# PSUM bank assignment for the gate-gathering matmuls between the routing stage and the expert FFN loop

A Trainium2 kernel in raw Bass, reviewed for correctness before it was run.

## The reference

~~~python
import numpy as np
import jax
import jax.numpy as jnp
def _softmax(x, axis=-1):
    return jax.nn.softmax(x, axis=axis)
def _gelu(x):
    return jax.nn.gelu(x, approximate=True)
def _silu(x):
    return jax.nn.silu(x)
def _sigmoid(x):
    return jax.nn.sigmoid(x)
def _layernorm(x, axis=-1, eps=1e-05):
    m = jnp.mean(x, axis=axis, keepdims=True)
    v = jnp.var(x, axis=axis, keepdims=True)
    return (x - m) / jnp.sqrt(v + eps)
def _scatter_add(tgt, idx, src, axis=0):
    return tgt.at[idx].add(src)
def _segment_sum(src, seg, n):
    return jax.ops.segment_sum(src, seg, n)
kernel_name = 'mk_xattn_ffn_d1_seqx_r4_236a9b'
def setup_inputs(seed: int=0):
    np.random.seed(seed)
    _w = jnp.asarray
    def _rec_inputs():
        import jax
        import jax.numpy as jnp
        _rk = jax.random.key(seed)
        x = -0.0002928 + 1 * jax.random.normal(jax.random.fold_in(_rk, 1), (2, 1024, 256), jnp.float32)
        _lenS = 1024 - jax.random.randint(jax.random.fold_in(_rk, 7), (2,), 0, max(1, 1024 // 4) + 1, jnp.int32)
        _lenS2 = 154 - jax.random.randint(jax.random.fold_in(_rk, 8), (2,), 0, max(1, 154 // 4) + 1, jnp.int32)
        _ctx_1024P = jax.random.normal(jax.random.fold_in(_rk, 11), (2, 16, 256), jnp.float32)
        _ctx_1024c = jax.random.dirichlet(jax.random.fold_in(_rk, 511), 0.3 * jnp.ones((16,), jnp.float32), (2, 154))
        _ctx_1024t = jnp.einsum('bsk,bkd->bsd', _ctx_1024c, _ctx_1024P)
        _ctx_1024t = _ctx_1024t * jax.lax.rsqrt(jnp.mean(jnp.square(_ctx_1024t)) + 1e-12) * 0.953939
        ctx_1024 = 0.000227908 + 0.99994 * (_ctx_1024t + 0.3 * jax.random.normal(jax.random.fold_in(_rk, 611), (2, 154, 256), jnp.float32))
        return (x, ctx_1024)
    x, ctx_1024 = _rec_inputs()
    def _L0_xattn_setup():
        import jax, jax.numpy as jnp
        import numpy as np
        HEADS = 16
        key = jax.random.key(seed)
        ks = jax.random.split(key, 6)
        b, n, m, dim = (2, 512, 128, 256)
        s = dim ** (-0.5)
        return {'x': jax.random.normal(ks[0], (b, n, dim), jnp.float32), 'mem': jax.random.normal(ks[1], (b, m, dim), jnp.float32), 'Wq': jax.random.normal(ks[2], (dim, dim), jnp.float32) * s, 'Wkv': jax.random.normal(ks[3], (dim, 2 * dim), jnp.float32) * s, 'Wout': jax.random.normal(ks[4], (dim, dim), jnp.float32) * s, 'bout': jnp.zeros((dim,), jnp.float32)}
    _L0_xattn_all = _L0_xattn_setup()
    _L0_xattn_in = {k: v for k, v in _L0_xattn_all.items() if k in ('Wq', 'Wkv', 'Wout', 'bout')}
    del _L0_xattn_all
    def _L0_ffn_setup():
        import jax, jax.numpy as jnp
        import numpy as np
        key = jax.random.key(seed)
        k0, k1, k2, k3 = jax.random.split(key, 4)
        B, S, D, F, E = (8, 512, 256, 512, 8)
        x = jax.random.normal(k0, (B, S, D), dtype=jnp.float32)
        Wg = jax.random.normal(k1, (D, E), dtype=jnp.float32) * 0.02
        W1 = jax.random.normal(k2, (E, D, F), dtype=jnp.float32) * 0.02
        W2 = jax.random.normal(k3, (E, F, D), dtype=jnp.float32) * 0.02
        return {'x': x, 'Wg': Wg, 'W1': W1, 'W2': W2}
    _L0_ffn_all = _L0_ffn_setup()
    _L0_ffn_in = {k: v for k, v in _L0_ffn_all.items() if k in ('Wg', 'W1', 'W2')}
    del _L0_ffn_all
    return {'x': x, 'ctx_1024': ctx_1024, 'L0_xattn_Wq': _L0_xattn_in['Wq'], 'L0_xattn_Wkv': _L0_xattn_in['Wkv'], 'L0_xattn_Wout': _L0_xattn_in['Wout'], 'L0_xattn_bout': _L0_xattn_in['bout'], 'L0_ffn_Wg': _L0_ffn_in['Wg'], 'L0_ffn_W1': _L0_ffn_in['W1'], 'L0_ffn_W2': _L0_ffn_in['W2']}
def reference(x, ctx_1024, L0_xattn_Wq, L0_xattn_Wkv, L0_xattn_Wout, L0_xattn_bout, L0_ffn_Wg, L0_ffn_W1, L0_ffn_W2):
    import jax
    import jax.numpy as jnp
    def _L0_xattn_ref(x, mem, Wq, Wkv, Wout, bout):
        import jax, jax.numpy as jnp
        import numpy as np
        HEADS = 16
        b, n, dim = x.shape
        h = HEADS
        d = dim // h
        scale = d ** (-0.5)
        mem_len = mem.shape[1]
        q = x @ Wq
        xc = jnp.concatenate((mem, x), axis=1)
        kv = xc @ Wkv
        k, v = jnp.split(kv, 2, axis=-1)
        def to_heads(t):
            bb, nn, _ = t.shape
            return t.reshape(bb, nn, h, d).transpose(0, 2, 1, 3)
        q, k, v = (to_heads(q), to_heads(k), to_heads(v))
        dots = jnp.einsum('bhid,bhjd->bhij', q, k) * scale
        j = dots.shape[-1]
        i_idx = jnp.arange(n)[:, None]
        j_idx = jnp.arange(j)[None, :]
        mask = j_idx > i_idx + mem_len
        dots = jnp.where(mask[None, None], -jnp.inf, dots)
        attn = jax.nn.softmax(dots, axis=-1)
        out = jnp.einsum('bhij,bhjd->bhid', attn, v)
        out = out.transpose(0, 2, 1, 3).reshape(b, n, dim)
        return out @ Wout + bout
    def _L0_ffn_ref(x, Wg, W1, W2):
        import jax, jax.numpy as jnp
        import numpy as np
        B, S, D = x.shape
        E = Wg.shape[1]
        T = B * S
        cap = max(1, T // E)
        xt = x.reshape(T, D)
        logits = xt @ Wg
        probs = jax.nn.softmax(logits, axis=-1)
        pT = probs.T
        _, top_idx = jax.lax.top_k(pT, cap)
        sel = jnp.zeros((E, T), dtype=bool).at[jnp.arange(E)[:, None], top_idx].set(True)
        masked = jnp.where(sel, pT, -jnp.inf)
        assigned = sel.any(axis=0)
        tok2exp = jnp.where(assigned, jnp.argmax(masked, axis=0), jnp.argmax(pT, axis=0))
        weights = jnp.take_along_axis(probs, tok2exp[:, None], axis=1)[:, 0]
        out = jnp.zeros_like(xt)
        for e in range(E):
            gate = jnp.where(tok2exp == e, weights, 0.0)
            h = jax.nn.gelu(xt @ W1[e], approximate=False) @ W2[e]
            out = out + gate[:, None] * h
        return out.reshape(B, S, D)
    x = x + _L0_xattn_ref(_layernorm(x, axis=-1), ctx_1024, L0_xattn_Wq, L0_xattn_Wkv, L0_xattn_Wout, L0_xattn_bout)
    x = x + _L0_ffn_ref(_layernorm(x, axis=-1), L0_ffn_Wg, L0_ffn_W1, L0_ffn_W2)
    return x
_drawn_inputs = setup_inputs
def setup_inputs(seed=0):
    import zlib
    import numpy as np
    out = dict(_drawn_inputs(seed))
    spreads = {'L0_xattn_bout': (0.0, 0.1)}
    factors = {'L0_ffn_Wg': 4.095, 'L0_ffn_W1': 3.907, 'L0_ffn_W2': 3.83}
    for name, (base, spread) in spreads.items():
        noise = np.random.default_rng([zlib.crc32(name.encode()), seed]).standard_normal(out[name].shape)
        drawn = base * np.exp(spread * noise) if base else spread * noise
        out[name] = jnp.asarray(drawn.astype(out[name].dtype))
    for name, factor in factors.items():
        out[name] = (out[name] * factor).astype(out[name].dtype)
    return out
~~~

## The kernel before

This version failed with a data race:

~~~text
PsumBankConflict: PSUM bank conflict (core 0): PE WRITE(ps) and the earlier DVE READ(ps) both use PSUM bank 7, partitions 0-31, and nothing orders them: the earlier instruction is DVE instruction #677 and engine PE is only synchronized with DVE instructions through #674. Two engines may not access one 2048-byte PSUM bank within the same 32-partition quadrant at the same time, reads included and whether or not their bytes overlap (here partitions 0-127 on DVE and 0-127 on PE): the bank is one single-ported RAM per partition and the hardware does not arbitrate. On trn2 the NEFF runs to completion and NRT reports TRAINIUM_NC_ERROR_TYPE_PSUM_COLLISION (NRT_EXEC_COMPLETED_WITH_ERR, code 1004), a colliding read can return corrupted data and a colliding Activation or DVE write is mostly dropped; measured for every pairing of a PE write, an Activation read or write and a DVE read or write in one block, clean across quadrants and across banks. Order the two with a semaphore wait, or put them on different banks. (neuron-cc's scheduler fences such pairs, in a pass concourse does not run; Tile serializes the accesses to each PSUM bank.)
[cut]
~~~

Parts that the change does not touch are left out, as marked.

~~~python
from contextlib import ExitStack
import concourse.bass as bass
from concourse import mybir
F32 = mybir.dt.float32
BF16 = mybir.dt.bfloat16
I32 = mybir.dt.int32
U32 = mybir.dt.uint32
U16 = mybir.dt.uint16
ALU = mybir.AluOpType
ACT = mybir.ActivationFunctionType
AX = mybir.AxisListType
P = 128
NB = 2
S = 1024
M = 154
D = 256
KT = D // P
H = 16
HD = D // H
NG = 4
GH = H // NG
J = M + S
JT = -(-J // P)
JP = JT * P
QT = S // P
T = NB * S
TT = T // P
E = 8
F = 512
FT = F // P
CAP = T // E
NS = (T + E * (P - 1)) // P + 1
SCALE = float(HD) ** -0.5
EPS = 1e-5
NPROD = 6
QPART = [0, 0, 1, 1, 0, 2]
KPART = [0, 1, 0, 1, 2, 0]
NPIECES = 10
NREM = 3
NSQ = 6
XW = 2 * D
RING = 4
NST = 3
NS = -(-NS // RING) * RING
NS_MOST = (T // P + E // 2) // RING * RING
NOWHERE = 1 << 20
KROWS = NPROD * HD
SROWS = KROWS + 2
VC = 32
SAFE = 70.0
NEG = -1.0e30
def first_query(t):
    return max(0, t * P - M)
STEP_TILES = [[0], [5, 6], [4, 7], [3, 8, 9], [1], [2]]
assert sorted(sum(STEP_TILES, [])) == list(range(JT))
STEPS = []
# ... lines 57 to 63 left out
NSTEP = len(STEPS)
# ... lines 65 to 72 left out
NPIECE = sum(len(max_pieces(qt)) for qt in range(QT))
# ... lines 74 to 84 left out
VALUE_PIECES = [halves(sorted(((t, a, z, c0 - q0) for (t, q0, c0) in step for (a, z) in split_at_bank(q0, S)),
                              key=lambda p: -p[1])) for step in STEPS]
LAST = NB * NG - 1
def xattn_ffn(nc, x, ctx, Wq, Wkv, Wout, bout, Wg, W1, W2, out, rows_d, qd, kd, sums_d, recs_d, force_shift=False):
    es = ExitStack()
    with es:
        def sb(name, shape, dt=F32):
            return es.enter_context(nc.sbuf_tensor(name, shape, dt))
        def sem(name):
            return es.enter_context(nc.semaphore(name))
# ... lines 95 to 98 left out
        VN = NB * JT * D
        v_all = wts[:, E * KT * F + E * FT * D - VN:].rearrange("p (b t n) -> p b t n", b=NB, t=JT)
        E_EARLY = (E * FT * D - VN) // (FT * D)
# ... lines 102 to 167 left out
        ps = es.enter_context(nc.psum_tensor("ps", [P, 4096], F32))
# ... lines 169 to 288 left out
        JOBS = jobs_of(0) + jobs_of(1)
        NBK = 8
# ... lines 291 to 294 left out
        QK = [n for n, j in enumerate(JOBS) if j[0] in "qk"]
        TR = [n for n, j in enumerate(JOBS) if j[0] in "tc"]
        VJ = [n for n, j in enumerate(JOBS) if j[0] == "v"]
        PER_HALF = 5
        PER_B = PER_HALF * KT
# ... lines 300 to 306 left out
        def work(n):
# ... lines 308 to 310 left out
            return a
        of_tile = work(TT * NS // 2).bitcast(BF16).rearrange("p (t n) -> p t n", t=TT)
        tile_v = work(TT * NS // 2).bitcast(BF16).rearrange("p (t n) -> p t n", t=TT)
        row_v = work(TT * NS // 2).bitcast(BF16).rearrange("p (t n) -> p t n", t=TT)
        gate_v = work(TT * 3 * NS // 2).bitcast(BF16).rearrange("p (t c n) -> p t c n", t=TT, c=3)
        in_tile = [work(P // 2).bitcast(BF16) for _ in range(TT)]
        xT_sb = [work(D) for _ in range(2)]
        hT_sb = [work(F) for _ in range(2)]
        y_sb = [work(D) for _ in range(RING)]
        xs_sb = [work(XW) for _ in range(RING)]
        WTILES = [0, 2, 4, 6, 12, 14, 8, 10]
        WBANK = [0, 1, 2, 3, 5, 2, 4, 3]
        BACK = [1, 6]
        FLIPPED = [0, 6, 5, 2, 0, 6, 4, 3]
        NXT = 3
        HC = GH * HD
# ... lines 327 to 330 left out
        TE = TT * E
# ... lines 332 to 359 left out
        r_base = rwork(1, 1)
        r_exp = rwork(1, NS)
        r_nt = rwork(1, E)
        r_end = rwork(1, E)
# ... lines 364 to 368 left out
        r_gs = rwork(1, TT * 3 // 2).bitcast(BF16).rearrange("p (t c) -> p t c", t=TT)
        r_mark = rwork(1, NS)
        r_tilev = rwork(1, TT // 2).bitcast(BF16)
        fcol_n = rwork(2, P // 2).bitcast(BF16)
        r_tx = rwork(2, NS * E)
        lower_e = rwork(2, P // 2).bitcast(BF16)
        ident_2 = rwork(2, P // 2).bitcast(BF16)
        slot_tok = sb("slot_tok", [P, NS], U32)
        slot_gate = sb("slot_gate", [P, NS])
        more = sb("more", [P, 1], I32)
        take_ix = [sb(f"take_ix{i}", [P, 1], U32) for i in range(RING)]
        give_ix = [sb(f"give_ix{i}", [P, 1], U32) for i in range(RING)]
        zero1 = sb("zero1", [P, 1], U32)
        r_texp = sb("r_texp", [P, NS], I32)
        LOW = 14
        TOP = LOW + 1
        SHIFTS = [list(range(14, -1, -2)), list(range(LOW - 2, -1, -2))]
        STEPS_OF = [[float(1 << (sh + TOP)) for sh in SHIFTS[0]], [float(1 << sh) for sh in SHIFTS[1]]]
        ROUNDS = len(SHIFTS[0]) + len(SHIFTS[1])
        TO_TILES = float(1 << 30)
        APART = 4096.0
# ... lines 390 to 409 left out
        def _(sp):
# ... lines 411 to 433 left out
            def stage(pa, b, m, products=range(NPROD)):
                for c in products:
                    for st, src, part, w in ((q_st, qd, QPART, S), (k_st, kd, KPART, J)):
                        sp.dma_start(st[pa][c:KROWS:NPROD, :, 0:w],
                                     src[bass.ds(b, 1), bass.ds(m, 1), part[c], GH * HD * pa:GH * HD * (pa + 1), :]
                                     .rearrange("b m (r d) n -> d (b m r) n", d=HD)).then_inc(qk_in[pa], 16)
            def weights(es, which, dst, src, landed, k):
# ... lines 441 to 519 left out
            with sp.If(fl > 0):
                for u in range(RING):
                    sp.wait_ge(sent[u], 16 * (NS // RING))
        @blk.gpsimd
        def _(pool):
# ... lines 525 to 621 left out
            with pool.If(fl > 0):
                with pool.Fori(NS_MOST // RING, NS // RING) as it:
                    for u in range(RING):
                        take(u, it * RING + u, it * (2 * RING) + u + 1)
# ... lines 626 to 629 left out
        def _(act):
# ... lines 631 to 784 left out
            with act.If(fl > 0):
                with act.Fori(NS_MOST // RING, NS // RING) as it:
                    ffn_w(0, it * RING)
                    ffn_x(0, it * RING)
                    tiles(it * RING, True)
        @blk.tensor
        def _(pe):
# ... lines 792 to 930 left out
                for i in range(2):
                    at = (t % QT + i) * P
                    for k in range(KT):
                        last = nc.tensor.matmul(bank(WBANK[n])[:, i * D:(i + 1) * D], pk[:, b, k, at:at + P], wout_sb[:, k, :],
                                                start=(k == 0), stop=(k == KT - 1))
                last.then_inc(wo_ready, 1)
            pe.wait_ge(exp_done, 2 * NG * NSTEP * GH + NST - 2)
            pe.wait_ge(scaled, NG)
            pe.wait_ge(w2_small, 32)
            wout(0)
            wout(1)
            for half in range(2):
                values(1, NSTEP - 1, 2 * NG - 1, half)
            def xt2(n, tiles):
                for i, t in enumerate(tiles):
                    src = (xn2a if t < QT else xn2b)[:, t % QT, :]
                    for k in range(KT):
                        last = nc.tensor.transpose(bank(FLIPPED[n])[:, (i * KT + k) * P:(i * KT + k + 1) * P],
                                                   src[:, k * P:(k + 1) * P], ident[:, :])
                last.then_inc(xt2_ready, 1)
            def logits(n, tiles):
                pe.wait_ge(xt2_done, n + 1)
                for i, t in enumerate(tiles):
                    for k in range(KT):
                        last = nc.tensor.matmul(bank(7)[:, t * E:(t + 1) * E],
                                                xt2_sb[:, n % NXT, (i * KT + k) * P:(i * KT + k + 1) * P], wg_sb[:, k, :],
                                                start=(k == 0), stop=(k == KT - 1))
                    last.then_inc(lg_ready, 1)
            def flip(n, half):
                pe.wait_ge(last_raw, n + 1)
                for i in range(4):
                    at = (4 * half + i) * P
                    last = nc.tensor.transpose(bank(4 + half)[:, i * P:(i + 1) * P], raw[:, at:at + P], ident[:, :])
                last.then_inc(flip_ready, 1)
            def back(n, half):
                pe.wait_ge(on_done, n + 1)
                for i in range(4):
                    last = nc.tensor.transpose(bank(BACK[half])[:, i * P:(i + 1) * P], on_sb[:, half, i * HC:(i + 2) * HC], ident[:, :])
                last.then_inc(back_ready, 1)
            pe.wait_ge(exp_done, 2 * NG * NSTEP * GH + NST - 1)
            wout(2)
            wout(3)
            pe.wait_ge(exp_done, 2 * NG * NSTEP * GH + NST)
            flip(0, 1)
            flip(1, 0)
            back(0, 1)
            pe.wait_ge(x1_done, 2)
            back(1, 0)
            pe.wait_ge(scaled, 2 * NG - 1)
            pe.wait_ge(back_done, 1)
            wout(4)
            pe.wait_ge(x1_done, 3)
            wout(5)
            pe.wait_ge(back_done, 2)
            wout(6)
            pe.wait_ge(x1_done, 4)
            wout(7)
            order = [(0, 1), (2, 3), (4, 5), (6, 7), (8, 9), (12, 13), (10, 11), (14, 15)]
            for n, tiles in enumerate(order):
                if tiles[0] < QT:
                    pe.wait_ge(xn2s_done, tiles[1] + 1)
                elif tiles[0] >= 12:
                    pe.wait_ge(xn2s_done, QT + tiles[1] - 11)
                else:
                    pe.wait_ge(xn2_done, tiles[1] - 7)
                if n == 2:
                    pe.wait_ge(x1_done, 5)
                elif n == 3:
                    pe.wait_ge(x1_done, 6)
                elif n == 6:
                    pe.wait_ge(x1_done, 7)
                elif n == 7:
                    pe.wait_ge(x1_done, 8)
                elif n >= 4:
                    pe.wait_ge(xt2_done, n - 3)
                xt2(n, tiles)
                if n >= 1:
                    logits(n - 1, order[n - 1])
            logits(7, order[7])
            def keep_running(n):
                for _ in range(n):
                    nc.tensor.matmul(bank(4)[:, 0:P], ones_b[:, :], same_e[:, :], start=True, stop=True)
            pe.wait_ge(probs_done, 1)
            nc.tensor.transpose(bank(0)[:, 0:P], r_probs, ident[:, :]).then_inc(pt_ready, 1)
            for i in range(ROUNDS):
                at = bank(1 + i % 2)[:, 0:3]
                nc.tensor.matmul(at, ones_b[:, :], offset_b[:, 0:3], start=True, stop=False, skip_group_check=True)
                pe.wait_ge(cnt_done, i + 1)
                nc.tensor.matmul(at[:, 0:2], same_e[:, :], cnt_d[:, 0:2], start=False, stop=True, skip_group_check=True)
                pe.wait_ge(acnt_done, i + 1)
                nc.tensor.matmul(at[:, 2:3], same_h[:, :], cnt_a[:, 0:1], start=False, stop=True,
                                 skip_group_check=True).then_inc(tot_ready, 1)
            at = bank(5)[:, 0:1]
            nc.tensor.matmul(at, ones_b[:, :], offset_b[:, 3:4], start=True, stop=False, skip_group_check=True)
            pe.wait_ge(acnt_done, ROUNDS + 1)
            nc.tensor.matmul(at, same_h[:, :], lt_n[:, 0:1], start=False, stop=False, skip_group_check=True)
            pe.wait_ge(cnt_done, ROUNDS + 1)
            nc.tensor.matmul(at, same_h[:, :], eq_n[:, 0:1], start=False, stop=False, skip_group_check=True)
            nc.tensor.matmul(at, prev_e[:, :], eq_n[:, 0:1], start=False, stop=True, skip_group_check=True).then_inc(tot_ready, 1)
            pe.wait_ge(sel_done, 1)
            nc.tensor.matmul(bank(6)[:, 0:P], r_sel, ident_2, start=True, stop=True).then_inc(selT_ready, 1)
            pe.wait_ge(ind_done, 1)
            nc.tensor.matmul(bank(2)[:, 0:P], r_ind[:, TT:], ones_b[:, :], start=True, stop=True).then_inc(tot_there, 1)
            rank = bank(1)[:, 0:TE]
            nc.tensor.matmul(rank, before[:, :], r_ind[:, TT:], start=True, stop=False, skip_group_check=True)
            nc.tensor.matmul(rank, unbefore, r_ind[:, 0:TE], start=False, stop=False, skip_group_check=True)
            pe.wait_ge(tot_done, 1)
            nc.tensor.matmul(bank(0)[:, 0:1], same_s[:, :], r_tot[:, 0:1], start=True, stop=True)
            nc.tensor.matmul(bank(0)[:, E:2 * E], r_tot, same_s[:, 0:TE:TT], start=True, stop=True).then_inc(n_ready, 1)
            nc.tensor.matmul(rank, r_tot, prev_s, start=False, stop=False, skip_group_check=True)
            pe.wait_ge(size_done, 1)
            nc.tensor.matmul(rank, r_size, lower_e, start=False, stop=True, skip_group_check=True).then_inc(rank_ready, 1)
            keep_running(20)
            pe.wait_ge(tile_v_done, 1)
            for t in range(TT):
                pe.wait_ge(tile_made, t + 1)
                if t == 0:
                    pe.wait_ge(row_v_done, 1)
                nc.tensor.matmul(bank(3)[:, 0:NS], in_tile[t], tile_v[:, t, :], start=(t == 0), stop=False, skip_group_check=True)
                last = nc.tensor.matmul(bank(3)[:, 0:NS], in_tile[t], row_v[:, t, :], start=False, stop=(t == TT - 1),
                                        skip_group_check=True)
            last.then_inc(slots_ready, 1)
            keep_running(40)
            pe.wait_ge(gate_v_done, 1)
            for t in range(TT):
                last = nc.tensor.matmul(bank(7)[:, 0:3 * NS], in_tile[t], gate_v[:, t, :, :].rearrange("p c n -> p (c n)"),
                                        start=(t == 0), stop=(t == TT - 1))
            last.then_inc(gates_ready, 1)
            def ffn_xt(u, k, nth):
                pa = u % 2
                pe.wait_ge(xs_in[u], nth)
                pe.wait_ge(fx_done, k + 1)
                for kk in range(KT):
                    last = nc.tensor.transpose(bank(pa)[:, kk * P:(kk + 1) * P], xs_sb[u][:, kk * P:(kk + 1) * P], ident[:, :])
                last.then_inc(fx_ready, 1)
            def ffn_w1(pa, k):
                pe.wait_ge(fw_done, k + 1)
                pe.wait_ge(fx_done, k + 1 + 2)
                pe.wait_ge(fg_done, k + 1)
                for c in range(FT):
                    for kk in range(KT):
                        last = nc.tensor.matmul(bank(2 + pa)[:, c * P:(c + 1) * P],
                                                w1c_sb[pa][:, kk * F + c * P:kk * F + (c + 1) * P],
                                                xT_sb[pa][:, kk * P:(kk + 1) * P], start=(kk == 0), stop=(kk == KT - 1))
                last.then_inc(fh_ready, 1)
            def ffn_w2(pa, k):
                e = pe.value_load(r_texp[0:1, bass.ds(k, 1)], min_val=0, max_val=E - 1)
                pe.wait_ge(fg_done, k + 1 + 2)
                pe.wait_ge(fy_done, k + 1)
                for kk in range(FT):
                    last = nc.tensor.matmul(bank(6 + pa)[:, 0:D], hT_sb[pa][:, kk * P:(kk + 1) * P],
                                            w2_sb[:, bass.ds(e * (FT * D) + kk * D, D)], start=(kk == 0), stop=(kk == FT - 1))
                last.then_inc(fy_ready, 1)
            keep_running(20)
            pe.wait_ge(w2_in, 16 * E)
            pe.wait_ge(texp_done, 2)
            def first(k, nth):
                ffn_xt(0, k, nth)
                ffn_w1(0, k)
                ffn_xt(1, k + 1, nth)
            def tiles(k, nth, last):
                for u in range(RING):
                    if u + 1 < RING or not last:
                        ffn_w1((u + 1) % 2, k + u + 1)
                    if u + 2 < RING or not last:
                        ffn_xt((u + 2) % RING, k + u + 2, nth if u + 2 < RING else nth + 16)
                    ffn_w2(u % 2, k + u)
            first(0, 16)
            with pe.Fori(0, NS_MOST // RING - 1) as it:
                tiles(it * RING, it * 16 + 16, False)
            tiles(NS_MOST - RING, 16 * (NS_MOST // RING), True)
            fl = pe.value_load(more[0:1, 0:1], min_val=0, max_val=1)
            with pe.If(fl > 0):
                with pe.Fori(NS_MOST // RING, NS // RING) as it:
                    first(it * RING, it * 16 + 16)
                    tiles(it * RING, it * 16 + 16, True)
        @blk.vector
        def _(v):
            steps = [0]
            def seq(ins):
                steps[0] += 1
                ins.then_inc(dve_step, 1)
                v.wait_ge(dve_step, steps[0])
            v.sem_inc(fy_done, 2)
            for pa in range(2):
                v.sem_inc(mx_done[pa], 2)
            nc.vector.memset(xcT[:, :, :, J:JP], 0.0).then_inc(pad_done, 1)
            def statistics(t, src):
                seq(nc.vector.bn_stats(stats[:, t, :], src))
                nc.vector.bn_aggr(mv[:, t, :], stats[:, t, :]).then_inc(dve_step, 1)
                steps[0] += 1
            def variances(c, done):
                v.wait_ge(dve_step, steps[0])
                nc.vector.tensor_scalar_add(ve[:, 4 * c:4 * c + 4], mv[:, 4 * c:4 * c + 4, 1], EPS).then_inc(done, 1)
            def refine(c, rooted):
                a, w = rstd[:, 4 * c:4 * c + 4], nt1[:, 4 * c:4 * c + 4]
                v.wait_ge(rooted, c + 1)
                seq(nc.vector.reciprocal(a, a))
                seq(nc.vector.tensor_tensor(w, a, a, ALU.mult))
                seq(nc.vector.tensor_tensor(w, w, ve[:, 4 * c:4 * c + 4], ALU.mult))
                seq(nc.vector.tensor_scalar(w, w, -0.5, 1.5, ALU.mult, ALU.add))
                seq(nc.vector.tensor_tensor(a, a, w, ALU.mult))
            def scale_rows(tiles, src, dst, done):
                for t in tiles:
                    nc.vector.tensor_scalar(dst(t), src(t), mv[:, t, 0:1], rstd[:, t:t + 1],
                                            ALU.subtract, ALU.mult).then_inc(done, 1)
            def normalise(c, rooted, src, dst, done):
                refine(c, rooted)
                scale_rows(range(4 * c, 4 * c + 4), src, dst, done)
            def stats_of(c):
                v.wait_ge(x_in[c], 16)
                for t in range(4 * c, 4 * c + 4):
                    nc.vector.bn_stats(stats[:, t, :], xres[:, t, :]).then_inc(dve_step, 1)
                    steps[0] += 1
            def means_of(c):
                v.wait_ge(dve_step, steps[0])
                for t in range(4 * c, 4 * c + 4):
                    nc.vector.bn_aggr(mv[:, t, :], stats[:, t, :]).then_inc(dve_step, 1)
                    steps[0] += 1
                variances(c, ve_done)
            def stats_in(c):
                stats_of(c)
                means_of(c)
            def scales_of(c):
                refine(c, sqrt_done)
            def rows_of(c, half):
                scale_rows(range(4 * c + 2 * half, 4 * c + 2 * half + 2), lambda t: xres[:, t, :], lambda t: xn[:, t, :], xn_done)
            def rows_in(c):
                scales_of(c)
                rows_of(c, 0)
                rows_of(c, 1)
            stats_in(0)
            rows_in(0)
            stats_in(1)
            rows_in(1)
            def indices(op, val):
                if op is None:
                    seq(nc.vector.tensor_copy(fcol[:, :], icol))
                    seq(nc.vector.tensor_copy(frow[:, 0:1], irow[:, :]))
                else:
                    seq(nc.vector.tensor_scalar(ic2, icol, val, None, op))
                    seq(nc.vector.tensor_scalar(ir2[:, :], irow[:, :], val, None, op))
                    seq(nc.vector.tensor_copy(fcol[:, :], ic2))
                    seq(nc.vector.tensor_copy(frow[:, 0:1], ir2[:, :]))
            def head_constants():
                v.wait_ge(iota_made, 3)
                v.wait_ge(ident_made, 2)
                nc.vector.tensor_copy(ident_b[:, :], ident[:, :]).then_inc(pad_done, 1)
                indices(ALU.logical_shift_right, 4)
                nc.vector.tensor_scalar(heads[:, :], fcol[:, :], frow[:, 0:1], None, ALU.is_equal).then_inc(heads_made, 1)
                v.wait_ge(heads_made, 1)
# ... lines 1182 to 1362 left out
            x1_pair(4)
            x1_pair(5)
            refine2(0, 0, QT, True)
            x1_pair(6)
            x1_pair(7)
            for n in range(4, 8):
                stats2(n)
            means2(QT, QT)
            refine2(1, QT, QT, True)
            scale_rows(range(8, 12), lambda t: xres[:, t, :], lambda t: xn2b[:, t - QT, :], xn2_done)
            seq(nc.vector.tensor_tensor(lower_e, before[:, :], prev_e[:, :], ALU.subtract))
            seq(nc.vector.tensor_scalar(lower_e, lower_e, 1.0 / TT, None, ALU.mult))
            seq(nc.vector.tensor_scalar(ident_2, ident_b[:, :], 2.0, None, ALU.mult))
            seq(nc.vector.memset(r_one, 1.0))
            kp3 = r_keep.rearrange("p (t e) -> p t e", e=E)
            seq(nc.vector.memset(r_keep, 1.0))
            seq(nc.vector.memset(kp3[:, :, 0:1], 0.0))
            seq(nc.vector.memset(r_ind[:, 0:TT], 0.0))
            seq(nc.vector.tensor_scalar(fcol_n, fcol[:, :], -1.0, None, ALU.mult))
            seq(nc.vector.tensor_scalar(r_mark, fcol[:, 0:NS], float(P), TO_TILES, ALU.mult, ALU.add))
            seq(nc.vector.tensor_scalar(r_tilev, fcol[:, 0:TT], float(P), float(T), ALU.mult, ALU.subtract))
            v.wait_ge(lg_ready, TT)
            lg = bank(7)[:, 0:TE].rearrange("p (t e) -> p t e", e=E)
            pr = r_probs.rearrange("p (e t) -> p t e", e=E)
            seq(nc.vector.reduce_max(r_max, lg, AX.X))
            nc.vector.tensor_tensor(pr, lg, r_max[:, :, None].broadcast_to([P, TT, E]), ALU.subtract).then_inc(lsub_done, 1)
            v.wait_ge(lexp_done, 1)
            seq(nc.vector.reduce_sum(r_max, pr, AX.X))
            seq(nc.vector.reciprocal(r_max, r_max))
            nc.vector.scalar_tensor_tensor(pr, pr, 0.5, r_max[:, :, None].broadcast_to([P, TT, E]),
                                           ALU.mult, ALU.mult).then_inc(probs_done, 1)
            v.wait_ge(pt_ready, 1)
            bits = bank(0)[:, 0:P].bitcast(I32)
            seq(nc.vector.tensor_scalar(r_int, bits, LOW, TOP, ALU.logical_shift_right, ALU.logical_shift_left))
            nc.vector.tensor_copy(r_key[0], r_int).then_inc(cand_made, 1)
            v.wait_ge(cand_made, 1)
            i = 0
            for half, shifts in enumerate(SHIFTS):
                c = start_c[:, half, :]
                if half == 1:
                    nc.vector.scalar_tensor_tensor(r_key[1], r_key[0], cand[:, 0:1], r_low, ALU.subtract, ALU.add).then_inc(cand_made, 1)
                    v.wait_ge(cand_made, i + 1)
                for n, w in enumerate(STEPS_OF[half]):
                    for j in range(1, 3):
                        last = nc.vector.tensor_scalar(r_junk[j], r_key[half], c[:, j:j + 1], 0.0, ALU.is_ge, ALU.add,
                                                       accum_out=cnt_d[:, j - 1:j])
                    last.then_inc(cnt_done, 1)
                    if i == 0:
                        seq(nc.vector.tensor_scalar(r_int, bits, (1 << LOW) - 1, None, ALU.bitwise_and))
                        seq(nc.vector.tensor_scalar(r_low, r_int, 1.0 - float(1 << LOW), None, ALU.add))
                    more_bits = n + 1 < len(shifts)
                    if more_bits:
                        seq(nc.vector.tensor_scalar(nxt[:, :], digit[:, i + 1, :], c[:, 0:1], None, ALU.add))
                    else:
                        seq(nc.vector.tensor_scalar(nxt[:, 0:1], c[:, 0:1], 0.5 * half, None, ALU.add))
                    v.wait_ge(tot_ready, i + 1)
                    seq(nc.vector.tensor_scalar(ndig[:, 0:3], bank(1 + i % 2)[:, 0:3], float(CAP) - 0.5, 0.0, ALU.is_ge, ALU.add,
                                                accum_out=ndig[:, 3:4]))
                    k = 4 if more_bits else 1
                    moved = nc.vector.scalar_tensor_tensor(cand[:, 0:k], ndig[:, 3:4].broadcast_to([P, k]), w, nxt[:, 0:k],
                                                           ALU.mult, ALU.add)
                    if more_bits or half == 1:
                        moved.then_inc(cand_made, 1)
                        v.wait_ge(cand_made, i + 2)
                    else:
                        seq(moved)
                    c = cand
                    i += 1
            thr = cand[:, 0:1]
            nc.vector.tensor_scalar(r_eq, r_key[1], thr, 0.0, ALU.is_equal, ALU.add, accum_out=eq_n[:, 0:1]).then_inc(cnt_done, 1)
            v.wait_ge(cnt_done, ROUNDS + 1)
            seq(nc.vector.tensor_tensor_scan(r_scan, r_one, r_eq, 0.0, ALU.mult, ALU.add))
            v.wait_ge(acnt_done, ROUNDS + 1)
            seq(nc.vector.scalar_tensor_tensor(r_order, r_side, APART, r_scan, ALU.mult, ALU.add))
            v.wait_ge(tot_ready, ROUNDS + 1)
            nc.vector.tensor_scalar(r_sel, r_order, bank(5)[:, 0:1], float(CAP), ALU.add, ALU.is_le).then_inc(sel_done, 1)
            v.wait_ge(selT_ready, 1)
            held3 = r_held.rearrange("p (t e) -> p t e", e=E)
            peak3 = r_peak.rearrange("p (t e) -> p t e", e=E)
            t3 = r_tmp.rearrange("p (e t) -> p t e", e=E)
            seq(nc.vector.tensor_tensor(held3.bitcast(I32), bank(6)[:, 0:P].rearrange("p (e t) -> p t e", e=E).bitcast(I32), pr.bitcast(I32),
                                        ALU.bitwise_or))
            seq(nc.vector.tensor_tensor_scan(r_peak, r_keep, r_held, 0.0, ALU.mult, ALU.max))
            nc.vector.tensor_tensor(r_ind3[:, 1:, :].rearrange("p e t -> p t e"), peak3,
                                    peak3[:, :, E - 1:E].broadcast_to([P, TT, E]), ALU.is_equal).then_inc(ind_done, 1)
            v.wait_ge(ind_done, 1)
            seq(nc.vector.tensor_tensor(r_hot, r_ind[:, TT:], r_ind[:, 0:TE], ALU.subtract))
            v.wait_ge(tot_there, 1)
            nc.vector.tensor_copy(r_tot, bank(2)[:, 0:P]).then_inc(tot_done, 1)
            v.wait_ge(tot_done, 1)
            seq(nc.vector.tensor_scalar(r_gint, peak3[:, :, E - 1].bitcast(I32), (1 << 30) - 1, None, ALU.bitwise_and))
            v.wait_ge(n_ready, 1)
            seq(nc.vector.tensor_scalar(r_base, bank(0)[:, 0:1], P / 2 - 0.5, TO_TILES, ALU.add, ALU.add))
            nc.vector.tensor_scalar(r_size, zeros_b[:, :], r_base, TO_TILES, ALU.add, ALU.subtract).then_inc(size_done, 1)
            v.wait_ge(size_done, 1)
            seq(nc.vector.tensor_scalar(r_nt, bank(0)[:, E:2 * E], P / 2 - 0.5, TO_TILES, ALU.add, ALU.add))
            v.wait_ge(rank_ready, 1)
            seq(nc.vector.tensor_tensor(r_tmp, bank(1)[:, 0:TE], r_hot, ALU.mult))
            seq(nc.vector.reduce_sum(r_pos, t3, AX.X))
            seq(nc.vector.tensor_scalar(r_up, r_pos, -(P / 2 - 0.5), TO_TILES, ALU.add, ALU.add))
            nc.vector.tensor_tensor(of_tile, r_up[:, :, None].broadcast_to([P, TT, NS]), r_mark[:, None, :].broadcast_to([P, TT, NS]),
                                    ALU.is_equal).then_inc(of_tile_done, 1)
            seq(nc.vector.scalar_tensor_tensor(r_lo, r_up, TO_TILES, r_pos, ALU.subtract, ALU.subtract))
            v.wait_ge(of_tile_done, 1)
            nc.vector.tensor_tensor(tile_v, of_tile, r_tilev[:, :, None].broadcast_to([P, TT, NS]), ALU.mult).then_inc(tile_v_done, 1)
            for t in range(TT):
                nc.vector.tensor_scalar(in_tile[t], fcol_n, r_lo[:, t:t + 1], None, ALU.is_equal).then_inc(tile_made, 1)
            seq(nc.vector.tensor_scalar(r_nt, r_nt, TO_TILES, 1.0 / P, ALU.subtract, ALU.mult))
            seq(nc.vector.tensor_tensor_scan(r_end, r_one[:, 0:E], r_nt, 0.0, ALU.mult, ALU.add))
            v.wait_ge(slots_ready, 1)
            nc.vector.tensor_scalar(slot_tok[:, :], bank(3)[:, 0:NS], float(T), None, ALU.add).then_inc(idx_done, 1)
            tx = r_tx.rearrange("p (j e) -> p j e", e=E)
            seq(nc.vector.tensor_tensor(tx, r_end[:, None, :].broadcast_to([P, NS, E]),
                                        fcol[:, 0:NS, None].broadcast_to([P, NS, E]), ALU.is_le))
            seq(nc.vector.reduce_sum(r_exp, tx, AX.X))
            nc.vector.tensor_scalar(r_texp[:, :], r_exp, float(E - 1), None, ALU.min).then_inc(texp_done, 1)
            nc.vector.tensor_scalar(more[:, :], r_end[:, E - 1:E], float(NS_MOST), None, ALU.is_gt).then_inc(texp_done, 1)
            gate = r_gint.bitcast(F32)
            seq(nc.vector.tensor_copy(r_gs[:, :, 0], gate))
            seq(nc.vector.tensor_tensor(r_gate, gate, r_gs[:, :, 0], ALU.subtract))
            seq(nc.vector.tensor_copy(r_gs[:, :, 1], r_gate))
            seq(nc.vector.tensor_tensor(r_gs[:, :, 2], r_gate, r_gs[:, :, 1], ALU.subtract))
            nc.vector.tensor_tensor(gate_v, of_tile[:, :, None, :].broadcast_to([P, TT, 3, NS]),
                                    r_gs[:, :, :, None].broadcast_to([P, TT, 3, NS]), ALU.mult).then_inc(gate_v_done, 1)
            v.wait_ge(gates_ready, 1)
            seq(nc.vector.tensor_scalar(slot_gate[:, :], bank(7)[:, 0:NS], 2.0, None, ALU.mult))
            for part in range(1, 3):
                seq(nc.vector.scalar_tensor_tensor(slot_gate[:, :], bank(7)[:, part * NS:(part + 1) * NS], 2.0, slot_gate[:, :],
                                                   ALU.mult, ALU.add))
            def ffn_y(u, k, nth, left):
                v.wait_ge(fy_ready, k + 1 + 2)
                v.wait_ge(xs_in[u], nth)
                if left is not None:
                    v.wait_ge(sent[u], left)
                nc.vector.scalar_tensor_tensor(y_sb[u], bank(6 + u % 2)[:, 0:D], slot_gate[:, bass.ds(k, 1)], xs_sb[u][:, D:XW],
                                               ALU.mult, ALU.add).then_inc(fy_done, 1)
            for u in range(RING):
                ffn_y(u, u, 16, None)
            with v.Fori(1, NS_MOST // RING) as it:
                for u in range(RING):
                    ffn_y(u, it * RING + u, it * 16 + 16, it * 16)
            v.wait_ge(texp_done, 2)
            fl = v.value_load(more[0:1, 0:1], min_val=0, max_val=1)
            with v.If(fl > 0):
                with v.Fori(NS_MOST // RING, NS // RING) as it:
                    for u in range(RING):
                        ffn_y(u, it * RING + u, it * 16 + 16, it * 16)
_INS = ["x", "ctx_1024", "L0_xattn_Wq", "L0_xattn_Wkv", "L0_xattn_Wout", "L0_xattn_bout",
        "L0_ffn_Wg", "L0_ffn_W1", "L0_ffn_W2"]
_OUTS = [((NB, S, D), "float32")]
_SCRATCH = [("token_rows", (T, XW), F32),
            ("q_cut", (NB, KT, 3, P, S), BF16),
            ("k_cut", (NB, KT, 3, P, J), BF16),
            ("sums", (NB * NG, GH, S), F32),
            ("reciprocals", (NB * NG, GH, S), F32)]
def kernel(**inputs):
    import numpy as _np
    import concourse.bacc as _bacc
    from concourse.bass_utils import run_bass_kernel_spmd as _run
    nc = _bacc.Bacc("TRN2", target_bir_lowering=False, num_devices=1)
    arrays, args = {}, []
    for name in _INS:
        a = _np.ascontiguousarray(inputs[name])
        arrays[f"in_{name}"] = a
        args.append(nc.dram_tensor(f"in_{name}", a.shape, mybir.dt.from_np(a.dtype), kind="ExternalInput").ap())
    for i, (shape, dtype) in enumerate(_OUTS):
        args.append(nc.dram_tensor(f"out_{i}", shape, mybir.dt.from_np(_np.dtype(dtype)), kind="ExternalOutput").ap())
    for name, shape, dtype in _SCRATCH:
        args.append(nc.dram_tensor(name, shape, dtype, kind="Internal").ap())
    xattn_ffn(nc, *args)
    r = _run(nc, [arrays], core_ids=[0])
    return r.results[0]["out_0"]
~~~

## The change

The gates of all 2048 tokens are moved to their slots by accumulating one-hot matmuls over 16 token tiles. The vector engine then combines the three bf16 parts into `slot_gate`. The change puts this product in PSUM bank 5, which the expert loop does not use, so the tensor engine can start the expert FFN while the vector engine is still reading the gates. The columns, the accumulation and the semaphores stay as they were.

~~~diff
--- before.py
+++ after.py
@@ -1052,9 +1052,9 @@
             last.then_inc(slots_ready, 1)
             keep_running(40)
             pe.wait_ge(gate_v_done, 1)
             for t in range(TT):
-                last = nc.tensor.matmul(bank(7)[:, 0:3 * NS], in_tile[t], gate_v[:, t, :, :].rearrange("p c n -> p (c n)"),
+                last = nc.tensor.matmul(bank(5)[:, 0:3 * NS], in_tile[t], gate_v[:, t, :, :].rearrange("p c n -> p (c n)"),
                                         start=(t == 0), stop=(t == TT - 1))
             last.then_inc(gates_ready, 1)
             def ffn_xt(u, k, nth):
                 pa = u % 2
@@ -1484,11 +1484,11 @@
             seq(nc.vector.tensor_tensor(r_gs[:, :, 2], r_gate, r_gs[:, :, 1], ALU.subtract))
             nc.vector.tensor_tensor(gate_v, of_tile[:, :, None, :].broadcast_to([P, TT, 3, NS]),
                                     r_gs[:, :, :, None].broadcast_to([P, TT, 3, NS]), ALU.mult).then_inc(gate_v_done, 1)
             v.wait_ge(gates_ready, 1)
-            seq(nc.vector.tensor_scalar(slot_gate[:, :], bank(7)[:, 0:NS], 2.0, None, ALU.mult))
+            seq(nc.vector.tensor_scalar(slot_gate[:, :], bank(5)[:, 0:NS], 2.0, None, ALU.mult))
             for part in range(1, 3):
-                seq(nc.vector.scalar_tensor_tensor(slot_gate[:, :], bank(7)[:, part * NS:(part + 1) * NS], 2.0, slot_gate[:, :],
+                seq(nc.vector.scalar_tensor_tensor(slot_gate[:, :], bank(5)[:, part * NS:(part + 1) * NS], 2.0, slot_gate[:, :],
                                                    ALU.mult, ALU.add))
             def ffn_y(u, k, nth, left):
                 v.wait_ge(fy_ready, k + 1 + 2)
                 v.wait_ge(xs_in[u], nth)
~~~

## The check

The check is the build for the chip, then a run in the instruction-level simulator with its race detector on. The run must end, and the outputs must be finite and agree with the reference within bounds. The ways it can end:

A. it passes
B. a data race: two accesses to the same memory (SBUF, PSUM or DRAM) that nothing orders, a PSUM bank conflict among them
C. a semaphore race: a wait that different increments can meet, or an increment or clear that is not ordered with a wait and can change what the wait sees
D. deadlock or hang: instructions wait on each other for ever, whether the build finds the cycle, the simulator stops, or the run times out
E. NaN or inf turns up in an output or on the way
F. wrong values: finite, but they differ from the reference by more than the check allows
G. a read of memory that was never written or still holds another tile's data, or an access out of bounds
H. the build refuses the kernel: no space, an operand or instruction that the hardware rules do not allow, or a check of the builder such as low-precision accumulation
I. the chip stops the program with an error

## The review, before the run

**The earlier conflict.** Of the DVE signals the PE takes before the FFN, `gate_v_done` is on the latest DVE instruction. After it, the DVE issues three reads of the gate product: one `tensor_scalar` and two `scalar_tensor_tensor`. If `gate_v` is #674, those reads are #675 to #677, which matches the report exactly.

The conflicting PE write is `ffn_w2(1, 1)` into `bank(6 + pa)`, which is bank 7. Its guard `pe.wait_ge(fy_done, k + 1)` asks for 2, and `v.sem_inc(fy_done, 2)` grants that at the start. Nothing therefore ordered the write after read #677.

**Bank 5 before the gates.**
- Flip, `wout(4)` and `xt2(2, ...)` all use bank 5. The PE has since waited for `x1_done` at 8, and `logits(7, ...)` for `xt2_done` at 8.
- The selection offset goes into `bank(5)[:, 0:1]`. Its DVE reader produces `r_sel`, which precedes `sel_done`. The PE waits for that, and later for `gate_v_done`, so the new write follows the read.
- The offset group ended with `stop=True`. The gate group opens with `start=(t == 0)`, and no other group is open in the bank.

**Bank 5 after the gates.** `ffn_xt` uses banks 0 and 1, `ffn_w1` banks 2 and 3, and `ffn_w2` banks 6 and 7. `keep_running` uses bank 4. The PE never writes bank 5 again, including inside the `If`, so the three reads need no release semaphore. The reads themselves follow `v.wait_ge(gates_ready, 1)`.

**Other first uses in the FFN.**
- Bank 7: its last DVE reads are now the logits reads, before `lsub_done` and far before `gate_v_done`.
- Bank 6: the `r_held` read precedes `ind_done`.
- Bank 0: `r_base` and `r_nt` are read before `tile_v_done`. Bank 1: `r_tmp` is read before it too.
- Bank 2: `r_tot` is copied before `tot_done`. Bank 3: `slot_tok` is computed before `gate_v_done`.

**Loop counts.** NS is 24 and NS_MOST is 20. `ffn_w2` for tile k needs `fy_done` at k+1. With two initial credits that means `ffn_y` of tile k-2 has finished, which is the previous user of that bank. The `fx_done` and `fg_done` waits follow the same pattern.

`first(0, 16)` covers transposes 0 and 1. Inside `tiles`, slots 0 and 1 of the next trip use `nth + 16`. The peeled call has k=16 and nth=80, equal to 16·5. The tail has `it` = 5 and asks for 96. DVE trips 1 to 4 ask for 32 to 80, which agrees.

`ffn_y` waits for `fy_ready` at k+3, so it needs two initial increments from a part not shown. The ACT side probably uses the same convention.

**Shapes and data.** The product has 3·24 = 72 columns, well inside the 512 fp32 of a bank. Every column read is written by all 16 matmuls. Writer and readers moved together: one matmul line and both DVE lines name `bank(5)`.

**Numerics.** Probabilities are halved before the OR with bit 30. The strongest selected value is therefore 0x7F000000, which is finite. The mask `(1 << 30) - 1` restores the half-probability and the factor 2.0 undoes the halving. Three bf16 parts recover the fp32 gate. Adding 2^30 rounds to multiples of 128, so tile numbers are exact. Token bases are multiples of 128 down to -2048 and are exact in bf16. Empty slots get token 2048.

**Safe elsewhere.** `slot_gate` is written and read only on the DVE, and written through `seq`. `gate_v`, `in_tile`, `xT_sb` and `hT_sb` come from successive `work` calls.

**Least trust.** The ACT and Pool halves of the FFN ring are not shown, and the previous run stopped before much of the ring had executed. A missing release for `hT_sb`, `xs_sb` or `w1c_sb`, or an ACT access to bank 5, could surface only now. The visible waits give no sign of either.

Chances: A 82%, B 7%, C 1%, D 2%, E 1%, F 4%, G 1%, H 1%, I 1%.

Forecast: A

## The result

The version produced NaN or inf.

~~~text
output 0 (2, 1024, 256): relative error nan (under 2e-2 is asked for); farthest at (0, 2, 0): nan for 0.9654839038848877; 8192 of 524288 elements are not finite
~~~

## The repair

A later version passed the same check. Against the failing version:

~~~diff
--- before.py
+++ after.py
@@ -379,19 +379,19 @@
         take_ix = [sb(f"take_ix{i}", [P, 1], U32) for i in range(RING)]
         give_ix = [sb(f"give_ix{i}", [P, 1], U32) for i in range(RING)]
         zero1 = sb("zero1", [P, 1], U32)
         r_texp = sb("r_texp", [P, NS], I32)
         LOW = 14
         TOP = LOW + 1
         SHIFTS = [list(range(14, -1, -2)), list(range(LOW - 2, -1, -2))]
         STEPS_OF = [[float(1 << (sh + TOP)) for sh in SHIFTS[0]], [float(1 << sh) for sh in SHIFTS[1]]]
         ROUNDS = len(SHIFTS[0]) + len(SHIFTS[1])
-        TO_TILES = float(1 << 30)
+        TO_TILES = float(3 << 29)
         APART = 4096.0
         jint = sb("jint", [P, 4], I32)
         digit = sb("digit", [P, ROUNDS, 4])
         cand = sb("cand", [P, 4])
         nxt = sb("nxt", [P, 4])
         ndig = sb("ndig", [P, 4])
         start_c = sb("start_c", [P, 2, 4])
         cnt_d = sb("cnt_d", [P, 2], BF16)
         cnt_a = sb("cnt_a", [P, 1], BF16)
~~~

## Why

The fault is in the rounding constant, not in the bank assignment. `TO_TILES = float(1 << 30)` is used to round a slot position to a tile start, by adding a number so large that its low bits fall away. In fp32 the step between neighbouring values is 128 from 2^30 up to 2^31, but only 64 just below 2^30.

The line that goes below is `seq(nc.vector.tensor_scalar(r_up, r_pos, -(P / 2 - 0.5), TO_TILES, ALU.add, ALU.add))`. It forms `r_pos` − 63.5 + 2^30. For positions 0 to 63 the first sum is negative, so the total lies below 2^30 and rounds to a multiple of 64.
- Position 0: −63.5 rounds to −64.
- Position 31: −32.5 is 31.5 from −64 and 32.5 from 0, so it rounds to −64.
- Position 32: −31.5 rounds to 0, which is right. Positions 32 to 63 are therefore unharmed, and from 64 up the sum is positive and the step is 128.

So positions 0 to 31 get `r_up` = 2^30 − 64. The marks they are compared with are `fcol[:, 0:NS]` times 128 plus 2^30, all multiples of 128. The `ALU.is_equal` that builds `of_tile` matches no tile for these tokens. Their rows of `of_tile`, and hence of `tile_v` and `gate_v`, are zero. `r_lo` is wrong too, −64 − `r_pos`, but it selects a row of values that are already zero.

The first 32 slots of tile 0 then receive no token. `slot_tok` becomes 0 + `float(T)` = 2048 there, the number of an empty slot, and 32 real tokens appear in no slot. Their output rows are never written, and the simulator fills unwritten memory with NaN. The message agrees: 8192 elements over 256 columns is exactly 32 rows.

The other roundings shown do not go negative. `r_base` and `r_nt` add +63.5 to counts that are at least 0.

The repair is one line, `TO_TILES = float(3 << 29)`, which is 1.5 · 2^30. That lies in the middle of the range where the step is 128, so small sums stay in that range on either side. Positions 0 to 127 give −63.5 to 63.5, and all round to 0. Every use shown takes the same constant, so marks, bases and the subtractions in `r_size`, `r_nt` and `r_lo` stay consistent. This is a cure, and the repaired version passed the same check.

The move of the gate product to `bank(5)` has nothing to do with the NaN. It removed the PSUM bank conflict, which had stopped the earlier version first. The constant was already in that version.

The evidence does not show the gather and scatter on the Pool engine or the making of `row_v`, so how an empty slot is skipped, that `row_v` is zero for these tokens, and that the 32 rows are left unwritten, is inferred, the last from the count and the fill rule. That `r_pos` counts from 0 also rests on the count: starting at 1 would lose 31 rows.

## On a chip

It would do harm on a chip as well. The Trainium skill's page "VectorE: DVE Perf Modes" states that this engine computes in fp32 internally, so the same rounding should lose the same 32 tokens. By inference their output rows would keep whatever the memory held, not necessarily NaN, and nothing shown says that an error would be raised.

## The review in hindsight

The bank analysis held: this run reports no conflict, and it reached the comparison of outputs. The step that went wrong is "Adding 2^30 rounds to multiples of 128, so tile numbers are exact." It took the fp32 step above 2^30 as valid on both sides and did not put a smallest position through the line.

The printed lines showed otherwise. `-(P / 2 - 0.5)` is −63.5, and a `r_pos` of 0 makes the sum 2^30 − 63.5, in the range where the step is 64. One evaluation gives 2^30 − 64, and `r_mark` holds no such value, so the equality in `of_tile` fails for that token. Trying positions 0, 31, 32 and 127 would have given the 32 lost tokens before any run.

The review put its doubt on the parts left out, with E at 1% and F at 4%. It noted that the earlier run had stopped before much of the FFN ring. The same early stop meant that the routing arithmetic had not been compared with the reference in that run, and the lines at fault were in view.

## What to carry to other kernels

When a kernel rounds by adding and later subtracting a large power of two, the step halves just below that power. Put the smallest and largest inputs through the sum, and note whether the offset makes it negative; 1.5 times the power keeps one step on both sides for sums smaller than half the power.

When a fix removes a race that stopped the run, the rest of the kernel may not yet have been checked against the reference. Divide the count of non-finite elements by the row width: here it came to exactly 32 rows' worth, which pointed to lost tokens.
